# Expert-output stores to the slot table moved from the sync engine to the scalar engine, with a new landing count

A Trainium2 kernel in raw Bass, reviewed for correctness before it was run.

## The reference

~~~python
import numpy as np
import jax
import jax.numpy as jnp
def _softmax(x, axis=-1):
    return jax.nn.softmax(x, axis=axis)
def _gelu(x):
    return jax.nn.gelu(x, approximate=True)
def _silu(x):
    return jax.nn.silu(x)
def _sigmoid(x):
    return jax.nn.sigmoid(x)
def _layernorm(x, axis=-1, eps=1e-05):
    m = jnp.mean(x, axis=axis, keepdims=True)
    v = jnp.var(x, axis=axis, keepdims=True)
    return (x - m) / jnp.sqrt(v + eps)
def _scatter_add(tgt, idx, src, axis=0):
    return tgt.at[idx].add(src)
def _segment_sum(src, seg, n):
    return jax.ops.segment_sum(src, seg, n)
kernel_name = 'mk_macaron_d1_jaxref_r8_19df3a'
def setup_inputs(seed: int=0):
    np.random.seed(seed)
    _w = jnp.asarray
    def _L0_attn_setup():
        import jax, jax.numpy as jnp
        import numpy as np
        EMBED = 256
        HEADS = 16
        HEAD_DIM = EMBED // HEADS
        CHUNK = 128
        BASE = 10000.0
        EPS = 1e-06
        def _alibi_log_decay(h):
            slopes = 2.0 ** (-8.0 * (jnp.arange(h, dtype=jnp.float32) + 1.0) / h)
            return -slopes
        def _lrpe_rotate(x):
            b, n, h, d = x.shape
            half = d // 2
            theta = BASE ** (-2.0 * jnp.arange(half, dtype=jnp.float32) / d)
            ang = jnp.arange(n, dtype=jnp.float32)[:, None] * theta[None, :]
            cos = jnp.cos(ang)[None, :, None, :]
            sin = jnp.sin(ang)[None, :, None, :]
            x1, x2 = (x[..., :half], x[..., half:])
            return jnp.concatenate([x1 * cos - x2 * sin, x1 * sin + x2 * cos], axis=-1)
        def _lightning_attn(q, k, v, log_lam):
            b, n, h, d = q.shape
            C = CHUNK
            nc = n // C
            qc = q.reshape(b, nc, C, h, d).transpose(1, 0, 2, 3, 4)
            kc = k.reshape(b, nc, C, h, d).transpose(1, 0, 2, 3, 4)
            vc = v.reshape(b, nc, C, h, d).transpose(1, 0, 2, 3, 4)
            i = jnp.arange(C, dtype=jnp.float32)
            diff = i[:, None] - i[None, :]
            D = jnp.where(diff[None] >= 0, jnp.exp(log_lam[:, None, None] * diff[None]), 0.0)
            decay_q = jnp.exp(log_lam[None, :] * (i[:, None] + 1.0))
            decay_k = jnp.exp(log_lam[None, :] * (C - 1.0 - i[:, None]))
            lam_C = jnp.exp(log_lam * C)
            def step(S, qkv):
                qi, ki, vi = qkv
                scores = jnp.einsum('bthd,bshd->bhts', qi, ki) * D[None]
                o_intra = jnp.einsum('bhts,bshd->bthd', scores, vi)
                o_inter = jnp.einsum('bthd,bhde->bthe', qi * decay_q[None, :, :, None], S)
                S_new = lam_C[None, :, None, None] * S + jnp.einsum('bshd,bshe->bhde', ki * decay_k[None, :, :, None], vi)
                return (S_new, o_intra + o_inter)
            S0 = jnp.zeros((b, h, d, d), q.dtype)
            _, o = jax.lax.scan(step, S0, (qc, kc, vc))
            return o.transpose(1, 0, 2, 3, 4).reshape(b, n, h, d)
        def _gated_group_rmsnorm(o, gate, weight):
            b, n, d = o.shape
            x = o * jax.nn.sigmoid(gate)
            xg = x.reshape(b, n, HEADS, HEAD_DIM)
            ms = jnp.mean(xg * xg, axis=-1, keepdims=True)
            xg = xg * jax.lax.rsqrt(ms + EPS)
            return xg.reshape(b, n, d) * weight
        key = jax.random.key(seed)
        ks = jax.random.split(key, 8)
        b, n, d = (2, 256, EMBED)
        std = 0.02
        return {'x': jax.random.normal(ks[0], (b, n, d), jnp.float32), 'Wq': jax.random.normal(ks[1], (d, d), jnp.float32) * std, 'Wk': jax.random.normal(ks[2], (d, d), jnp.float32) * std, 'Wv': jax.random.normal(ks[3], (d, d), jnp.float32) * std, 'Wo': jax.random.normal(ks[4], (d, d), jnp.float32) * std, 'Wg1': jax.random.normal(ks[5], (d, HEAD_DIM), jnp.float32) * std, 'Wg2': jax.random.normal(ks[6], (HEAD_DIM, d), jnp.float32) * std, 'norm_weight': jnp.ones((d,), jnp.float32)}
    _L0_attn_in = _L0_attn_setup()
    def _L0_ffn_setup():
        import jax, jax.numpy as jnp
        import numpy as np
        N_GROUP = 8
        TOPK_GROUP = 3
        TOP_K = 6
        ROUTED_SCALE = 1.0
        key = jax.random.key(seed)
        ks = jax.random.split(key, 8)
        B, S, H, I, E = (2, 256, 256, 128, 32)
        SI = 2 * I
        s = 0.02
        return {'hidden_states': jax.random.normal(ks[0], (B, S, H), jnp.float32), 'gate_weight': jax.random.normal(ks[1], (E, H), jnp.float32) * s, 'w1': jax.random.normal(ks[2], (E, I, H), jnp.float32) * s, 'w2': jax.random.normal(ks[3], (E, H, I), jnp.float32) * s, 'w3': jax.random.normal(ks[4], (E, I, H), jnp.float32) * s, 'sw1': jax.random.normal(ks[5], (SI, H), jnp.float32) * s, 'sw2': jax.random.normal(ks[6], (H, SI), jnp.float32) * s, 'sw3': jax.random.normal(ks[7], (SI, H), jnp.float32) * s}
    _L0_ffn_in = _L0_ffn_setup()
    _d = {'L0_attn_x': _L0_attn_in['x'], 'L0_attn_Wq': _L0_attn_in['Wq'], 'L0_attn_Wk': _L0_attn_in['Wk'], 'L0_attn_Wv': _L0_attn_in['Wv'], 'L0_attn_Wo': _L0_attn_in['Wo'], 'L0_attn_Wg1': _L0_attn_in['Wg1'], 'L0_attn_Wg2': _L0_attn_in['Wg2'], 'L0_attn_norm_weight': _L0_attn_in['norm_weight'], 'L0_ffn_gate_weight': _L0_ffn_in['gate_weight'], 'L0_ffn_w1': _L0_ffn_in['w1'], 'L0_ffn_w2': _L0_ffn_in['w2'], 'L0_ffn_w3': _L0_ffn_in['w3'], 'L0_ffn_sw1': _L0_ffn_in['sw1'], 'L0_ffn_sw2': _L0_ffn_in['sw2'], 'L0_ffn_sw3': _L0_ffn_in['sw3']}
    _x0 = _d['L0_attn_x']
    _d['L0_attn_x'] = jax.random.normal(jax.random.fold_in(jax.random.key(seed), 1), (2, 1024, 256), dtype=_x0.dtype)
    del _x0
    return _d
def reference(L0_attn_x, L0_attn_Wq, L0_attn_Wk, L0_attn_Wv, L0_attn_Wo, L0_attn_Wg1, L0_attn_Wg2, L0_attn_norm_weight, L0_ffn_gate_weight, L0_ffn_w1, L0_ffn_w2, L0_ffn_w3, L0_ffn_sw1, L0_ffn_sw2, L0_ffn_sw3):
    def _L0_attn_ref(x, Wq, Wk, Wv, Wo, Wg1, Wg2, norm_weight):
        import jax, jax.numpy as jnp
        import numpy as np
        EMBED = 256
        HEADS = 16
        HEAD_DIM = EMBED // HEADS
        CHUNK = 128
        BASE = 10000.0
        EPS = 1e-06
        def _alibi_log_decay(h):
            slopes = 2.0 ** (-8.0 * (jnp.arange(h, dtype=jnp.float32) + 1.0) / h)
            return -slopes
        def _lrpe_rotate(x):
            b, n, h, d = x.shape
            half = d // 2
            theta = BASE ** (-2.0 * jnp.arange(half, dtype=jnp.float32) / d)
            ang = jnp.arange(n, dtype=jnp.float32)[:, None] * theta[None, :]
            cos = jnp.cos(ang)[None, :, None, :]
            sin = jnp.sin(ang)[None, :, None, :]
            x1, x2 = (x[..., :half], x[..., half:])
            return jnp.concatenate([x1 * cos - x2 * sin, x1 * sin + x2 * cos], axis=-1)
        def _lightning_attn(q, k, v, log_lam):
            b, n, h, d = q.shape
            C = CHUNK
            nc = n // C
            qc = q.reshape(b, nc, C, h, d).transpose(1, 0, 2, 3, 4)
            kc = k.reshape(b, nc, C, h, d).transpose(1, 0, 2, 3, 4)
            vc = v.reshape(b, nc, C, h, d).transpose(1, 0, 2, 3, 4)
            i = jnp.arange(C, dtype=jnp.float32)
            diff = i[:, None] - i[None, :]
            D = jnp.where(diff[None] >= 0, jnp.exp(log_lam[:, None, None] * diff[None]), 0.0)
            decay_q = jnp.exp(log_lam[None, :] * (i[:, None] + 1.0))
            decay_k = jnp.exp(log_lam[None, :] * (C - 1.0 - i[:, None]))
            lam_C = jnp.exp(log_lam * C)
            def step(S, qkv):
                qi, ki, vi = qkv
                scores = jnp.einsum('bthd,bshd->bhts', qi, ki) * D[None]
                o_intra = jnp.einsum('bhts,bshd->bthd', scores, vi)
                o_inter = jnp.einsum('bthd,bhde->bthe', qi * decay_q[None, :, :, None], S)
                S_new = lam_C[None, :, None, None] * S + jnp.einsum('bshd,bshe->bhde', ki * decay_k[None, :, :, None], vi)
                return (S_new, o_intra + o_inter)
            S0 = jnp.zeros((b, h, d, d), q.dtype)
            _, o = jax.lax.scan(step, S0, (qc, kc, vc))
            return o.transpose(1, 0, 2, 3, 4).reshape(b, n, h, d)
        def _gated_group_rmsnorm(o, gate, weight):
            b, n, d = o.shape
            x = o * jax.nn.sigmoid(gate)
            xg = x.reshape(b, n, HEADS, HEAD_DIM)
            ms = jnp.mean(xg * xg, axis=-1, keepdims=True)
            xg = xg * jax.lax.rsqrt(ms + EPS)
            return xg.reshape(b, n, d) * weight
        b, n, d = x.shape
        q = (x @ Wq).reshape(b, n, HEADS, HEAD_DIM)
        k = (x @ Wk).reshape(b, n, HEADS, HEAD_DIM)
        v = (x @ Wv).reshape(b, n, HEADS, HEAD_DIM)
        q = jax.nn.silu(q)
        k = jax.nn.silu(k)
        q = _lrpe_rotate(q)
        k = _lrpe_rotate(k)
        log_lam = _alibi_log_decay(HEADS)
        o = _lightning_attn(q, k, v, log_lam).reshape(b, n, d)
        gate = x @ Wg1 @ Wg2
        o = _gated_group_rmsnorm(o, gate, norm_weight)
        return o @ Wo
    def _L0_ffn_ref(hidden_states, gate_weight, w1, w2, w3, sw1, sw2, sw3):
        import jax, jax.numpy as jnp
        import numpy as np
        N_GROUP = 8
        TOPK_GROUP = 3
        TOP_K = 6
        ROUTED_SCALE = 1.0
        B, S, H = hidden_states.shape
        x = hidden_states.reshape(-1, H)
        T = x.shape[0]
        E = gate_weight.shape[0]
        logits = x.astype(jnp.float32) @ gate_weight.astype(jnp.float32).T
        scores = jax.nn.softmax(logits, axis=-1)
        per_group = E // N_GROUP
        group_scores = scores.reshape(T, N_GROUP, per_group).max(axis=-1)
        _, group_idx = jax.lax.top_k(group_scores, TOPK_GROUP)
        group_mask = jax.nn.one_hot(group_idx, N_GROUP, dtype=scores.dtype).sum(axis=1)
        score_mask = jnp.repeat(group_mask, per_group, axis=1)
        tmp_scores = jnp.where(score_mask > 0, scores, 0.0)
        topk_weight, topk_idx = jax.lax.top_k(tmp_scores, TOP_K)
        topk_weight = topk_weight / (topk_weight.sum(axis=-1, keepdims=True) + 1e-20)
        topk_weight = topk_weight * ROUTED_SCALE
        combine = jnp.zeros((T, E), scores.dtype).at[jnp.arange(T)[:, None], topk_idx].add(topk_weight)
        def body(acc, ws):
            ew1, ew2, ew3, ce = ws
            h = jax.nn.silu(x @ ew1.T) * (x @ ew3.T)
            return (acc + ce[:, None] * (h @ ew2.T), None)
        y, _ = jax.lax.scan(body, jnp.zeros_like(x), (w1, w2, w3, combine.T))
        shared = jax.nn.silu(x @ sw1.T) * (x @ sw3.T) @ sw2.T
        return (y + shared).reshape(B, S, H)
    x = L0_attn_x
    x = x + 0.5 * _L0_ffn_ref(_layernorm(x, axis=-1), L0_ffn_gate_weight, L0_ffn_w1, L0_ffn_w2, L0_ffn_w3, L0_ffn_sw1, L0_ffn_sw2, L0_ffn_sw3)
    x = x + _L0_attn_ref(_layernorm(x, axis=-1), L0_attn_Wq, L0_attn_Wk, L0_attn_Wv, L0_attn_Wo, L0_attn_Wg1, L0_attn_Wg2, L0_attn_norm_weight)
    x = x + 0.5 * _L0_ffn_ref(_layernorm(x, axis=-1), L0_ffn_gate_weight, L0_ffn_w1, L0_ffn_w2, L0_ffn_w3, L0_ffn_sw1, L0_ffn_sw2, L0_ffn_sw3)
    return x
_drawn_inputs = setup_inputs
def setup_inputs(seed=0):
    import zlib
    import numpy as np
    out = dict(_drawn_inputs(seed))
    spreads = {'L0_attn_norm_weight': (1.0, 0.2)}
    factors = {'L0_attn_Wg1': 8.0,
     'L0_attn_Wg2': 8.0,
     'L0_ffn_gate_weight': 8.0,
     'L0_ffn_w1': 8.0,
     'L0_ffn_w2': 8.0,
     'L0_ffn_w3': 8.0,
     'L0_ffn_sw1': 3.466,
     'L0_ffn_sw2': 3.456,
     'L0_ffn_sw3': 3.446}
    for name, (base, spread) in spreads.items():
        noise = np.random.default_rng([zlib.crc32(name.encode()), seed]).standard_normal(out[name].shape)
        drawn = base * np.exp(spread * noise) if base else spread * noise
        out[name] = jnp.asarray(drawn.astype(out[name].dtype))
    for name, factor in factors.items():
        out[name] = (out[name] * factor).astype(out[name].dtype)
    return out
~~~

## The kernel before

This version passed the check below.

Parts that the change does not touch are left out, as marked.

~~~python
import itertools
import numpy as np
import concourse.bass as bass
from concourse import mybir
from contextlib import ExitStack
F32 = mybir.dt.float32
F16 = mybir.dt.float16
I32 = mybir.dt.int32
ALU = mybir.AluOpType
ACT = mybir.ActivationFunctionType
AX = mybir.AxisListType
P = 128
B, N, H = 2, 1024, 256
T = B * N
NT = T // P
KC = H // P
E, I = 32, 128
NG, TOPG, TOPK = 8, 3, 6
EG = E // NG
SI = 256
HEADS, HD = 16, 16
HC = P // HD
CH = N // P
ST = (T * TOPK + E * (P - 1)) // P
ST += ST % 2
NQ = ST // 2
NB = T * TOPK // P
NP = NB // 2
RR = 36
SPAN = (RR + 1) * P
LN_EPS, RMS_EPS = 1e-5, 1e-6
WE = KC * 2 * I
WG = EG * WE
RX = 8
EDGE = 8
AHEAD = 4
FILLS, FILL = 6, 8
EARLY = 2
GONE = 6
REST = TOPK - EARLY
ADDS = REST + EARLY - 1
RY = 2
RA = 2 * RY
KEEP = 28
RO = 4
PADG, PADE = 2 * NG - TOPG, E + 8 - TOPK
TB, KS = 512, SI // P
QKV = 3 * H
SLOT = 48
SPARE = 32
RB = 2
NOW, LATE = (0, 2), (1, 3)
# ... lines 53 to 60 left out
CONST, CONST_W = constant_layout()
OWN, OWN_W = CONST["odd"][0], CONST_W - CONST["odd"][0]
def begun(value):
    return not isinstance(value, int) or value > 0
def last_of(value, most):
    return min(value, most) if isinstance(value, int) else value
def hold(eng, sem, value, held):
    eng.wait_ge(sem, value)
    eng.sem_inc(held, 1)
class Chain:
    def __init__(self, eng, sem):
# ... lines 72 to 76 left out
    def loop(self, turns, steps, body, start=0):
        before = self.n
        with self.eng.Fori(start, start + turns) as it:
            self.n, self.k = it * steps + (before - start * steps), 0
            body(it)
            assert self.k == steps, (self.k, steps)
        self.n = before + turns * steps
def program(nc, x_in, w13_in, w2_in, gate_in, sw13_in, sw2_in, wqkv_in, wg1_in, wg2_in, wo_in, nw_in,
            const_in, turn_in, out, table, y_table, columns_table):
    ctx = ExitStack()
    with ctx:
        def sb(name, shape, dt=F32):
            return ctx.enter_context(nc.sbuf_tensor(name, shape, dt))
        def sem(name):
            return ctx.enter_context(nc.semaphore(name))
        bank = [ctx.enter_context(nc.psum_tensor(f"bank{i}", [P, 512], F32)) for i in range(8)]
# ... lines 93 to 101 left out
        s_c, s_big, s_shared = sem("s_c"), sem("s_big"), sem("s_shared")
        s_held, s_half, s_fill = sem("s_held"), sem("s_half"), sem("s_fill")
        s_again = [sem(f"s_again{n}") for n in range(T // TB)]
        s_rows, s_yst = [sem(f"s_rows{u}") for u in range(RX)], [sem(f"s_yst{u}") for u in range(RY)]
        e_xp, e_in, e_xt, e_h, e_s, e_g, e_gp, e_gt, e_yp, e_y = (
            sem(f"e_{n}") for n in ("xp", "in", "xt", "h", "s", "g", "gp", "gt", "yp", "y"))
        ch, chp = Chain(nc.vector, sem("s_ch")), Chain(nc.gpsimd, sem("s_chp"))
# ... lines 109 to 121 left out
        N_BIG = NG + NG // 2
# ... lines 123 to 134 left out
        def ffn(f):
            with ExitStack() as mem:
                combine, share = (mem.enter_context(nc.sbuf_tensor(f"{n}_{f}", [P, NT * TOPK], dt))
                                  for n, dt in (("combine", I32), ("share", F32)))
                ring, sw13, sw2 = (mem.enter_context(nc.sbuf_tensor(f"{n}_{f}", [P, width], F32)) for n, width in (
                    ("ring", KC * SPAN), ("sw13", KC * 2 * SI), ("sw2", KS * H)))
                if f == 0:
# ... lines 142 to 145 left out
                    back_ok = [ctx.enter_context(nc.semaphore(f"a_back{b}")) for b in range(RB)]
                    def gather_rows(j, b):
                        for k in range(REST):
                            col = (j // B + b * CH) * TOPK + k
                            nc.gpsimd.indirect_dma_start(
                                out=back[j % RB][:, k * H:(k + 1) * H], out_offset=None, in_=y_table,
                                in_offset=bass.IndirectOffsetOnAxis(ap=combine[:, col:col + 1], axis=0)
                            ).then_inc(back_ok[j % RB], 16)
                    all_there, shared = moe(f, combine, share, ring, area, sw13, sw2)
                    attention(share, back, back_ok, gather_rows, all_there, shared, area, sw13, sw2, staged, ring)
                else:
                    moe(f, combine, share, ring, None, sw13, sw2)
        def moe(f, combine, share, ring, area, sw13, sw2):
            with ExitStack() as mem:
                def sb(name, shape, dt=F32):
                    return mem.enter_context(nc.sbuf_tensor(f"{name}_{f}", shape, dt))
                def sem(name):
                    return ctx.enter_context(nc.semaphore(f"{name}_{f}"))
# ... lines 164 to 172 left out
                at = list(itertools.accumulate([0, P, 2 * P, P, E, E, E, E, E, E, 6 * NT, NT * 8, W6, W6,
                                                P // 2, P // 2, W6 // 2, W6 // 2]))
                ones, own, most, start, end, few, count, first_row, pad, st, top_slot, *others = (
                    mids[:, a:b] for a, b in itertools.pairwise(at))
                inti, intj = (a.bitcast(I32) for a in others[:2])
# ... lines 178 to 182 left out
                else:
                    y = [sb(f"ey{u}", [P, 4 * H]) for u in range(RY)]
                    products = GONE * WE
                    s1, *gTs = [w13[:, products + n * KS * TB:products + (n + 1) * KS * TB] for n in range(3)]
                    spare = (NB % RR + 1) * P
                    again = [ring[:, a:a + KC * TB] for a in (spare, spare + KC * TB, SPAN + spare, 0)]
                    returned = [back[:, i * H:(i + 1) * H] for i in range(KEEP)] + spared
                slots, which = sb("slots", [P, NB], I32), sb("which", [P, 2 * ST], I32)
                last_of_column = sb("lastcol", [P, 1], I32)
                top = sb("top", [P, NT * 8])
# ... lines 193 to 195 left out
                red, red2 = sb("red", [P, NT]), sb("red2", [P, NT])
                low, first_token, lap = sb("low", [P, NG - TOPG]), sb("first_token", [P, 1]), sb("lap", [P, 2])
                msk16 = back[:, NT * H + 3 * E16:NT * H + 3 * E16 + E16 // 2].bitcast(F16) if f else sb("msk16", [P, E16], F16)
                parts, taken = [], 0
# ... lines 200 to 216 left out
                s_last = [sem(f"s_last{q}") for q in range(4)] if f else []
                s_there, s_add = sem("s_there"), sem("s_add")
                s_out, s_here = (sem("s_out"), None) if f else (None, sem("s_here"))
                bT, bPos, bL, bIdx = bank[0:2], bank[1], bank[2], bank[3]
                bS, bYs = (bank[0:4], bank[4:8]) if f else (bank[4:8], (bank[0], bank[2], bank[6], bank[7]))
                its = range(T // TB) if f else NOW
                bX, bH, bG, bY = bank[0:2], bank[2:4], bank[4:6], bank[6:8]
                done, read = f * NQ, f * NP
                def v3(ap, k):
                    return ap.rearrange("p (t k) -> p t k", k=k)
# ... lines 227 to 232 left out
                with nc.Block() as block:
                    @block.sync
                    def _(sp):
                        if f == 0:
                            load_small(sp)
                        sp.dma_start(sw13[:, :], sw13_in).then_inc(s_shared, 16)
                        sp.dma_start(sw2[:, :], sw2_in).then_inc(s_shared, 16)
                        tables = table.rearrange("(q t p) h -> q p t h", q=4, p=P)
                        for q in range(4):
                            sp.wait_ge(s_xn, (q + 1) * NT // 4)
                            sp.dma_start(tables[q], xn[:, q * NT // 4 * H:(q + 1) * NT // 4 * H].rearrange(
                                "p (t h) -> p t h", h=H)).then_inc(s_st, 16)
                        if f == 1:
                            sp.wait_ge(s_xt, NT)
                            sp.dma_start(columns_table, xnT[:, :]).then_inc(s_st, 16)
                        if f == 0:
                            sp.wait_ge(s_xt, NT)
                            sp.dma_start(
                                columns_table[:, 0:KC * len(LATE) * TB].rearrange("p (k i t) -> p k i t", k=KC, t=TB),
                                xnT[:, :].rearrange("p (k i t) -> p k i t", k=KC, t=TB)[:, :, LATE[0]::2, :]).then_inc(s_st, 16)
                            load_experts(sp)
                            sp.wait_ge(s_big, N_BIG * 16)
                        def store(it, u):
                            m = it * RY + u
                            sp.wait_ge(e_y, done + m * 2 + 2)
                            sp.dma_start(y_table.rearrange("(p t) h -> p t h", t=ST)[:, bass.ds(m * 4, 4), :],
                                         y[u].rearrange("p (t h) -> p t h", h=H)).then_inc(s_yst[u], 16)
                            if f == 1 or u > 0:
                                sp.wait_ge(s_yst[(u - 1) % RY], (it + f * (NQ // 2 // RY) + (u > 0)) * 16)
                            else:
                                sp.wait_ge(s_yst[(u - 1) % RY], it * 16)
                            sp.sem_inc(s_there, 4)
                        turns = NQ // 2 // RY - 2
                        if f == 0:
                            with sp.Fori(0, FILLS) as it:
                                sp.dma_start(
                                    y_table.rearrange("(p t) h -> p t h", t=ST)[:, bass.ds(it * FILL + ST - FILLS * FILL, FILL), :],
                                    w13[:, 0:FILL * H].rearrange("p (t h) -> p t h", h=H)).then_inc(s_fill, 16)
                                for u in range(RY):
                                    store(it, u)
                            sp.wait_ge(s_fill, FILLS * 16)
                        with sp.Fori(0 if f else FILLS, turns) as it:
                            for u in range(RY):
                                store(it, u)
                        sp.wait_ge(e_h, done + NQ - EDGE)
                        if f == 0:
                            sp.dma_start(area[:, 0:KC * len(LATE) * TB], columns_table[:, 0:KC * len(LATE) * TB]
                                         ).then_inc(s_here, 16)
                        else:
                            stored = columns_table.rearrange("p (k i t) -> p i k t", k=KC, t=TB)
                            for it in range(T // TB):
                                sp.dma_start(again[it].rearrange("p (k t) -> p k t", k=KC), stored[:, it]).then_inc(s_again[it], 16)
                        for it in range(turns, turns + 2):
                            for u in range(RY):
                                store(it, u)
                        for u in range(RY):
                            sp.wait_ge(s_yst[u], (f + 1) * (NQ // 2 // RY) * 16)
                        sp.sem_inc(s_there, 4)
                        if f == 1:
                            outs = out.rearrange("(q t p) h -> q p t h", q=4, p=P)
                            w = NT * H // 4
                            for q in range(4):
                                sp.wait_ge(s_add, (TOPK - 1) * NT + (q + 1) * NT // 4)
                                sp.dma_start(outs[q], x[:, q * w:(q + 1) * w].rearrange("p (t h) -> p t h", h=H)
                                             ).then_inc(s_out, 16)
                            sp.wait_ge(s_out, 4 * 16)
                    @block.gpsimd
                    def _(pool):
                        if f == 0:
                            nc.gpsimd.memset(half[:, :], -0.5).then_inc(s_half, 1)
                            chp(nc.gpsimd.memset(eps_ln[:, :], LN_EPS))
                        def sentinels():
                            for k in range(NG - TOPG):
                                value = -3.1e38 - 5e36 * k
                                nc.gpsimd.memset(low[:, k:k + 1], value)
                                last = nc.gpsimd.memset(v3(group, PADG)[:, :, NG + k:NG + k + 1], value)
# ... lines 309 to 315 left out
                        for k in range(NT // 2):
                            pool.wait_ge(s_var, 2 * k + 2)
                            inverse_root(chp, rs[:, 2 * k:2 * k + 2], v3(mv[:, :], 2)[:, 2 * k:2 * k + 2, 1], s_rstd)
                            if f == 1 and k == 1:
                                sentinels()
                        pool.wait_ge(s_st, 80)
                        pool.wait_ge(s_slots, 1)
                        for q in range(NP):
                            if f == 0 and AHEAD <= q < EDGE + RX + AHEAD:
                                pool.wait_ge(e_xp, q - AHEAD - max(0, q - EDGE - AHEAD) // EDGE + 1)
                            elif AHEAD <= q < EDGE + AHEAD:
                                pool.wait_ge(e_xp, read + q - AHEAD + 1)
                            elif q >= RX:
                                pool.wait_ge(e_xp, read + q - RX + 1)
                            for a in range(2):
                                t = 2 * q + a
                                pool.indirect_dma_start(
                                    out=rows[q % RX][:, a * H:(a + 1) * H], out_offset=None, in_=table,
                                    in_offset=bass.IndirectOffsetOnAxis(ap=slots[:, t:t + 1], axis=0)
                                ).then_inc(s_rows[q % RX], 16)
                        def stored(k):
                            end = pool.value_load(last_of_column[k:k + 1, 0:1], min_val=1, max_val=ST)
                            hold(pool, s_there, end + 4, s_held)
                        pool.wait_ge(s_known, 2)
                        pool.wait_ge(e_xp, read + NP)
                        for n in range(columns):
                            k = TOPK - 1 - n
                            stored(k)
                            for i in range(NT):
                                g = n * NT + i
                                if g == (KEEP if f else NT):
                                    pool.wait_ge(e_h, done + GONE * NT // 2)
                                    pool.wait_ge(e_yp, done + GONE * NT // 2)
                                if g >= len(returned):
                                    pool.wait_ge(s_add, g - len(returned) + 1)
                                pool.indirect_dma_start(
                                    out=returned[g % len(returned)], out_offset=None, in_=y_table,
                                    in_offset=bass.IndirectOffsetOnAxis(
                                        ap=combine[:, i * TOPK + k:i * TOPK + k + 1], axis=0)
                                ).then_inc(s_back[n] if n < TOPK - 1 else s_last[i // 4], 16)
                    @block.scalar
                    def _(act):
# ... lines 358 to 381 left out
                        if f == 0:
                            silu(0)
                        exponentials()
                        for i in range(NT):
                            numbered(i)
                            if f == 0 and i == 2:
                                silu(1)
                        def gate(q, u):
                            act.wait_ge(e_h, done + q + 1)
                            if begun(q - 1):
                                act.wait_ge(e_g, done + q - 1)
                            nc.scalar.activation(two(es[u % 2][:, :]), part(u, 0), ACT.Silu).then_inc(e_s, 1)
                        def output(q, u, lap):
                            act.wait_ge(e_yp, done + q + 1)
                            stored = (f * (NQ // RA) + lap) * 16
                            if u % 2 == 0 and begun(stored):
                                act.wait_ge(s_yst[u // 2], stored)
                            nc.scalar.copy(y[u // 2][:, u % 2 * 2 * H:(u % 2 + 1) * 2 * H], bY[u % 2][:, :]).then_inc(e_y, 1)
                        def columns_of(t, n):
                            _, values = nc.values_load_multi_w_load_instructions(
                                which[0:1, bass.ds(t + ST, n)], engines=[mybir.EngineType.Activation], min_val=0,
                                max_val=RR * P - 1, skip_runtime_bounds_check_because="within the ring")
                            return list(values)
                        def tile_columns(q, u, column):
                            act.wait_ge(e_in, done + q + 1)
                            if begun(q - 1):
                                act.wait_ge(e_h, done + q - 1)
                            for a in range(2):
                                last = nc.scalar.copy(xt[u % 2][:, a * H:(a + 1) * H].rearrange("p (k i) -> p k i", k=KC),
                                                      blocks[:, :, bass.ds(column[a], P)])
                            last.then_inc(e_xt, 1)
                        def pairs(q0, lap, n=RA, first=False, more=True):
                            column = columns_of(q0 * 2 + 2, 2 * n if more else 2 * n - 2)
                            for i in range(n):
                                if i < n - 1 or more:
                                    tile_columns(q0 + i + 1, i + 1, column[2 * i:2 * i + 2])
                                gate(q0 + i, i)
                                if i > 1 or not first:
                                    output(q0 + i - 2, (i - 2) % RA, lap - (i < 2))
                        act.wait_ge(s_known, 1)
                        tile_columns(0, 0, columns_of(0, 2))
                        pairs(0, 0, first=True)
                        with act.Fori(0, NQ // RA - 2) as it:
                            pairs(it * RA + RA, it + 1)
                        pairs(NQ - RA, NQ // RA - 1, more=False)
                        for u in range(2):
                            output(NQ - 2 + u, RA - 2 + u, NQ // RA - 1)
                        if f == 1:
                            for it in range(T // TB):
                                silu(it)
                    @block.vector
                    def _(dve):
                        def stats(i):
                            if f == 0 and i % 4 == 0:
                                dve.wait_ge(s_x[i // 4], 16)
                            ch(nc.vector.bn_stats(st[:, 6 * i:6 * i + 6], x[:, i * H:(i + 1) * H]))
                            dve.sem_inc(s_held, 1)
                            nc.vector.bn_aggr(mv[:, 2 * i:2 * i + 2], st[:, 6 * i:6 * i + 6]).then_inc(s_var, 1)
                        def norm(i):
                            if i % 2 == 0:
                                dve.wait_ge(s_rstd, i // 2 + 1)
                            nc.vector.tensor_scalar(xn[:, i * H:(i + 1) * H], x[:, i * H:(i + 1) * H],
# ... lines 444 to 493 left out
                        ch(nc.vector.scalar_tensor_tensor(first_row[:, :], first_row[:, :], 1.0, count[:, :], ALU.add, ALU.subtract))
                        ch(nc.vector.tensor_tensor_scan(end[:, :], ones[:, 0:E], inti[:, 0:E], 0.0, ALU.mult, ALU.add))
                        ch(nc.vector.scalar_tensor_tensor(start[:, :], end[:, :], 1.0, inti[:, 0:E], ALU.add, ALU.subtract))
                        ch(nc.vector.tensor_tensor(pad[:, :], start[:, :], first_row[:, :], ALU.subtract))
                        ch(nc.vector.tensor_tensor(count[:, :], inti[:, 0:E], count[:, :], ALU.subtract))
                        ch(nc.vector.tensor_scalar(few[:, :], end[:, :], first_token[:, :], None, ALU.is_le))
                        ch(nc.vector.tensor_reduce(red[:, 0:1], few[:, :], AX.X, ALU.add))
                        ch(nc.vector.tensor_scalar(red[:, 0:1], red[:, 0:1], float(E - 1), None, ALU.min))
# ... lines 502 to 537 left out
                        for n in range(1, NB // RR + 1):
                            ch(nc.vector.tensor_scalar(lap[:, n - 1:n], tile_start, float(n * RR * P), float(RR * P),
                                                       ALU.is_ge, ALU.mult))
                        for n in range(1, NB // RR + 1):
                            ch(nc.vector.tensor_tensor(tile_start, tile_start, lap[:, n - 1:n], ALU.subtract))
                        nc.vector.tensor_scalar(own[:, P:2 * P], ident, tile_start, None, ALU.mult).then_inc(s_own, 1)
                        dve.wait_ge(s_idx, NT)
                        nc.vector.tensor_scalar(slots[:, :], bIdx[:, 0:NB], -1.0, None, ALU.add).then_inc(s_slots, 1)
                        dve.wait_ge(s_which, 1)
                        nc.vector.tensor_copy(which[:, :], bPos[:, 0:2 * ST]).then_inc(s_known, 1)
                        dve.wait_ge(s_e, 1)
                        ch(nc.vector.scalar_tensor_tensor(v3(equal[:, :], E), v3(place[:, :], E), 0.0,
# ... lines 550 to 556 left out
                        digits(top_slot[:, :])
                        nc.vector.scalar_tensor_tensor(combine[:, :], lo16[:, :], float(ST), hi16[:, :], ALU.mult, ALU.add)
                        dve.wait_ge(s_which, 2)
                        ch(nc.vector.tensor_reduce(red[:, 0:1], bIdx[:, 0:P], AX.X, ALU.max))
# ... lines 561 to 572 left out
                        def copy_in(q, u, at):
                            dve.wait_ge(e_xp, read + q + 1)
                            if begun(q - 1):
                                dve.wait_ge(e_xt, done + q - 1)
                            new = bX[u % 2][:, :].rearrange("p (a k i) -> p k a i", a=2, k=KC)
                            last = nc.vector.tensor_copy(
                                blocks[:, :, bass.ds(at, 2 * P)].rearrange("p k (a i) -> p k a i", a=2), new)
                            if isinstance(q, int) and q and q % (RR // 2) == 0:
                                last = nc.vector.tensor_copy(blocks[:, :, RR * P:SPAN], new[:, :, 0])
                            last.then_inc(e_in, 1)
                        def multiply(q, u):
                            dve.wait_ge(e_s, done + q + 1)
                            if begun(q - 1):
                                dve.wait_ge(e_gp, done + q - 1)
                            nc.vector.tensor_tensor(two(eg[u % 2][:, :]), two(es[u % 2][:, :]), part(u, 1), ALU.mult
                                                    ).then_inc(e_g, 1)
                        def copy_mid(q, u):
                            dve.wait_ge(e_gp, done + q + 1)
                            if begun(q - 1):
                                dve.wait_ge(e_yp, done + q - 1)
                            nc.vector.tensor_copy(egT[u % 2][:, :], bG[u % 2][:, 0:2 * P]).then_inc(e_gt, 1)
                        def weights():
# ... lines 595 to 607 left out
                        def add_row(n, i, before, shared):
# ... lines 609 to 617 left out
                            nc.vector.scalar_tensor_tensor(
                                x[:, i * H:(i + 1) * H], returned[g % len(returned)], share[:, i * TOPK + k:i * TOPK + k + 1],
                                x[:, i * H:(i + 1) * H], ALU.mult, ALU.add).then_inc(s_add, 1)
                        def pairs(q0, n, at=None, first=False):
                            for i in range(n):
                                q = q0 + i
# ... lines 624 to 674 left out
                    def _(pe):
# ... lines 676 to 757 left out
                        pe.wait_ge(s_own, 1)
                        nc.tensor.matmul(bPos[:, 0:2 * ST], ones[:, 0:P], own[:, 0:2 * ST], start=True, stop=True).then_inc(s_which, 1)
                        pe.wait_ge(s_slots, 1)
                        pe.wait_ge(s_own, 2)
# ... lines 762 to 766 left out
                        def experts_of(t, n):
                            _, values = nc.values_load_multi_w_load_instructions(
                                which[0:1, bass.ds(t, n)], engines=[mybir.EngineType.PE], min_val=0, max_val=E - 1,
                                skip_runtime_bounds_check_because="at most the last expert")
                            return list(values)
                        def transpose_in(q, u, lap):
                            pe.wait_ge(s_rows[u], (f * (NP // RX) + lap + 1) * 32)
                            if begun(q - 1):
                                pe.wait_ge(e_in, done + q - 1)
                            for a in range(2):
                                for k in range(KC):
# ... lines 778 to 780 left out
                        def up(q, u, expert):
                            pe.wait_ge(e_xt, done + q + 1)
                            if begun(q - 1):
                                pe.wait_ge(e_g, done + q - 1)
                            for a in range(2):
                                for k in range(KC):
                                    last = nc.tensor.matmul(
                                        bH[u % 2][:, a * 2 * I:(a + 1) * 2 * I],
                                        xt[u % 2][:, a * H + k * P:a * H + (k + 1) * P],
                                        w13[:, bass.ds(expert[a] * WE + k * 2 * I, 2 * I)],
                                        start=(k == 0), stop=(k == KC - 1))
                            last.then_inc(e_h, 1)
                        def transpose_mid(q, u):
                            pe.wait_ge(e_g, done + q + 1)
                            if begun(q - 1):
                                pe.wait_ge(e_gt, done + q - 1)
                            for a in range(2):
                                last = nc.tensor.transpose(bG[u % 2][:, a * P:(a + 1) * P], eg[u % 2][:, a * I:(a + 1) * I], ident)
                            last.then_inc(e_gp, 1)
                        def down(q, u, expert):
                            pe.wait_ge(e_gt, done + q + 1)
                            if begun(q - 1):
                                pe.wait_ge(e_y, done + q - 1)
                            for a in range(2):
                                last = nc.tensor.matmul(bY[u % 2][:, a * H:(a + 1) * H], egT[u % 2][:, a * I:(a + 1) * I],
                                                        w2[:, bass.ds(expert[a] * H, H)], start=True, stop=True)
                            last.then_inc(e_yp, 1)
                        def pairs(q0, lap, n=RX, more=True, first=False):
                            known = {} if first else {i - 4: v for i, v in enumerate(experts_of(q0 * 2 - 4, 4))}
                            for i in range(n):
                                q = q0 + i
                                if more and not (isinstance(q, int) and q + 2 >= NP):
                                    transpose_in(q + 2, (i + 2) % RX, lap + (i + 2) // RX)
                                if i % 4 == 0:
                                    known.update((2 * i + a, v) for a, v in enumerate(experts_of(q * 2, 8)))
                                if first and i == 1:
                                    pe.wait_ge(s_known, 2)
                                up(q, i, [known[2 * i], known[2 * i + 1]])
                                if i or not first:
                                    transpose_mid(q - 1, i + 1)
                                if first and i == 2 and f == 0:
                                    pe.wait_ge(s_yc, 2 * len(its))
                                if i > 1 or not first:
                                    down(q - 2, i, [known[2 * i - 4], known[2 * i - 3]])
                            return known
# ... lines 826 to 828 left out
                        pe.wait_ge(s_big, (N_BIG + 2 * f) * 16)
                        pairs(0, 0, first=True)
                        with pe.Fori(0, NP // RX - 2) as it:
                            pairs(it * RX + RX, it + 1)
                        pairs(NP - RX, NP // RX - 1)
                        with pe.Fori(0, (NQ - NP) // 4) as it:
                            pairs(it * 4 + NP, 0, n=4, more=False)
                        known = experts_of(NQ * 2 - 4, 4)
                        transpose_mid(NQ - 1, NQ - 1)
                        down(NQ - 2, NQ - 2, known[0:2])
                        down(NQ - 1, NQ - 1, known[2:4])
                        if f == 0:
                            pe.wait_ge(s_here, 16)
                            pe.wait_ge(e_in, NP)
                            late_products(area, sw13, 0, 0).then_inc(s_h, 1)
                        if f == 1:
                            shared_in(0)
                            pe.wait_ge(e_y, done + NQ)
                            for it in range(1, T // TB):
                                shared_in(it)
# ... lines 849 to 851 left out
                            results(7)
                return s_there, (s_h, s_si, s_g, s_y, s_yc)
        def attention(share, back, back_ok, gather_rows, all_there, shared, area, sw13, sw2, staged, ring):
            with ExitStack() as mem:
                def sb(name, shape, dt=F32):
                    return mem.enter_context(nc.sbuf_tensor(f"{name}_a", shape, dt))
                def pair(name, width, rows=P):
                    return [sb(f"{name}{b}", [rows, width]) for b in range(B)]
                def sem(name):
                    return ctx.enter_context(nc.semaphore(f"a_{name}"))
# ... lines 862 to 906 left out
                STEPS = range(1, NT + 2)
# ... lines 908 to 911 left out
                with nc.Block() as block:
# ... lines 913 to 938 left out
                    def _(pool):
                        def swapped(j, b):
                            n = j // B
                            pool.wait_ge(silu_ok, j + 1)
                            pool.wait_ge(turn_ok[n % 2], (n // 2 + 1) * 16)
                            if j:
                                pool.wait_ge(rot_ok, j)
                            swap_half(nc.gpsimd, n, 0).then_inc(swap_ok, 1)
                        def roots(j):
                            if not -4 <= j < NT:
                                return
                            at = roots_of(j)
                            pool.wait_ge(var_ok, last_of(j + 5, NT))
                            if j >= 0:
                                pool.wait_ge(eps_ok, j + 1)
                            if j > 1:
                                pool.wait_ge(wide_ok, j - 1)
                            if j > -3:
                                pool.wait_ge(xn_ok, last_of(j + 3, NT))
                                pool.wait_ge(shift_ok, last_of(j + 3, NT))
                            nc.gpsimd.tensor_tensor(root[j % 2][:, at], power[j % 2][:, at],
                                                    half[:, 0:1].broadcast_to([P, at.stop - at.start]), ALU.pow
                                                    ).then_inc(root_ok, 1)
                        pool.wait_ge(all_there, ST + 4)
                        for j in range(RB):
                            gather_rows(j, j % B)
                        for j in range(RB - 5, NT + 2):
                            roots(j - 1)
                            if j + 5 < NT:
                                pool.wait_ge(add_ok, (j + 5 - RB + 1) * ADDS)
                                gather_rows(j + 5, (j + 5) % B)
                            if j > -2:
                                at(swapped, j + 2)
                    @block.tensor
                    def _(pe):
                        def late_in(n, half):
                            if n:
                                pe.wait_ge(late_g if half else late_si, H0 + n)
                            late_products(area, sw13, n, half).then_inc(late_h, 1)
                        def late_results(v):
                            pe.wait_ge(late_g, H0 + v // 2 + 1)
                            for i in (2 * v % 4, 2 * v % 4 + 1):
# ... lines 981 to 1424 left out
def constants():
# ... lines 1426 to 1429 left out
    values = {
        "ident": np.eye(P), "before": (p[:, None] < p[None, :]), "iota": np.tile(p, (P, 1)),
# ... lines 1432 to 1458 left out
def kernel(**inputs):
# ... lines 1460 to 1482 left out
    args = [nc.dram_tensor("in_" + k, v.shape, F32, kind="ExternalInput").ap() for k, v in arrays.items()]
    args.append(nc.dram_tensor("out_x", (T, H), F32, kind="ExternalOutput").ap())
    args.append(nc.dram_tensor("token_table", (T, H), F32, kind="Internal").ap())
    args.append(nc.dram_tensor("slot_table", (ST * P, H), F32, kind="Internal").ap())
    args.append(nc.dram_tensor("token_columns", (P, KC * T), F32, kind="Internal").ap())
# ... lines 1488 to 1491 left out
~~~

## The change

The scalar engine, which copies each expert result out of PSUM into `y`, now also issues the DMA that stores `y` into `y_table`, so the store no longer waits for a hop to the sync engine. The sync engine keeps the fills and only counts stores that have landed, adding 4 to `s_there` per store. Because a count now means landed rather than issued, the readers wait for `end` and `ST` instead of `end + 4` and `ST + 4`. The scalar loop is split in the first FFN so that it waits for the fills before it stores into the columns they cover.

~~~diff
--- before.py
+++ after.py
@@ -251,30 +251,23 @@
                                 columns_table[:, 0:KC * len(LATE) * TB].rearrange("p (k i t) -> p k i t", k=KC, t=TB),
                                 xnT[:, :].rearrange("p (k i t) -> p k i t", k=KC, t=TB)[:, :, LATE[0]::2, :]).then_inc(s_st, 16)
                             load_experts(sp)
                             sp.wait_ge(s_big, N_BIG * 16)
-                        def store(it, u):
-                            m = it * RY + u
-                            sp.wait_ge(e_y, done + m * 2 + 2)
-                            sp.dma_start(y_table.rearrange("(p t) h -> p t h", t=ST)[:, bass.ds(m * 4, 4), :],
-                                         y[u].rearrange("p (t h) -> p t h", h=H)).then_inc(s_yst[u], 16)
-                            if f == 1 or u > 0:
-                                sp.wait_ge(s_yst[(u - 1) % RY], (it + f * (NQ // 2 // RY) + (u > 0)) * 16)
-                            else:
-                                sp.wait_ge(s_yst[(u - 1) % RY], it * 16)
+                        def landed(it, u):
+                            sp.wait_ge(s_yst[u], (it + f * (NQ // 2 // RY) + 1) * 16)
                             sp.sem_inc(s_there, 4)
                         turns = NQ // 2 // RY - 2
                         if f == 0:
                             with sp.Fori(0, FILLS) as it:
                                 sp.dma_start(
                                     y_table.rearrange("(p t) h -> p t h", t=ST)[:, bass.ds(it * FILL + ST - FILLS * FILL, FILL), :],
                                     w13[:, 0:FILL * H].rearrange("p (t h) -> p t h", h=H)).then_inc(s_fill, 16)
                                 for u in range(RY):
-                                    store(it, u)
+                                    landed(it, u)
                             sp.wait_ge(s_fill, FILLS * 16)
                         with sp.Fori(0 if f else FILLS, turns) as it:
                             for u in range(RY):
-                                store(it, u)
+                                landed(it, u)
                         sp.wait_ge(e_h, done + NQ - EDGE)
                         if f == 0:
                             sp.dma_start(area[:, 0:KC * len(LATE) * TB], columns_table[:, 0:KC * len(LATE) * TB]
                                          ).then_inc(s_here, 16)
@@ -283,12 +276,9 @@
                             for it in range(T // TB):
                                 sp.dma_start(again[it].rearrange("p (k t) -> p k t", k=KC), stored[:, it]).then_inc(s_again[it], 16)
                         for it in range(turns, turns + 2):
                             for u in range(RY):
-                                store(it, u)
-                        for u in range(RY):
-                            sp.wait_ge(s_yst[u], (f + 1) * (NQ // 2 // RY) * 16)
-                        sp.sem_inc(s_there, 4)
+                                landed(it, u)
                         if f == 1:
                             outs = out.rearrange("(q t p) h -> q p t h", q=4, p=P)
                             w = NT * H // 4
                             for q in range(4):
@@ -334,9 +324,9 @@
                                     in_offset=bass.IndirectOffsetOnAxis(ap=slots[:, t:t + 1], axis=0)
                                 ).then_inc(s_rows[q % RX], 16)
                         def stored(k):
                             end = pool.value_load(last_of_column[k:k + 1, 0:1], min_val=1, max_val=ST)
-                            hold(pool, s_there, end + 4, s_held)
+                            hold(pool, s_there, end, s_held)
                         pool.wait_ge(s_known, 2)
                         pool.wait_ge(e_xp, read + NP)
                         for n in range(columns):
                             k = TOPK - 1 - n
@@ -396,8 +386,12 @@
                             stored = (f * (NQ // RA) + lap) * 16
                             if u % 2 == 0 and begun(stored):
                                 act.wait_ge(s_yst[u // 2], stored)
                             nc.scalar.copy(y[u // 2][:, u % 2 * 2 * H:(u % 2 + 1) * 2 * H], bY[u % 2][:, :]).then_inc(e_y, 1)
+                            if u % 2:
+                                act.wait_ge(e_y, done + q + 1)
+                                act.dma_start(y_table.rearrange("(p t) h -> p t h", t=ST)[:, bass.ds((lap * RY + u // 2) * 4, 4), :],
+                                              y[u // 2].rearrange("p (t h) -> p t h", h=H)).then_inc(s_yst[u // 2], 16)
                         def columns_of(t, n):
                             _, values = nc.values_load_multi_w_load_instructions(
                                 which[0:1, bass.ds(t + ST, n)], engines=[mybir.EngineType.Activation], min_val=0,
                                 max_val=RR * P - 1, skip_runtime_bounds_check_because="within the ring")
@@ -420,10 +414,14 @@
                                     output(q0 + i - 2, (i - 2) % RA, lap - (i < 2))
                         act.wait_ge(s_known, 1)
                         tile_columns(0, 0, columns_of(0, 2))
                         pairs(0, 0, first=True)
-                        with act.Fori(0, NQ // RA - 2) as it:
-                            pairs(it * RA + RA, it + 1)
+                        if f == 0:
+                            with act.Fori(1, FILLS + 2) as it:
+                                pairs(it * RA, it)
+                            act.wait_ge(s_fill, FILLS * 16)
+                        with act.Fori(1 if f else FILLS + 2, NQ // RA - 1) as it:
+                            pairs(it * RA, it)
                         pairs(NQ - RA, NQ // RA - 1, more=False)
                         for u in range(2):
                             output(NQ - 2 + u, RA - 2 + u, NQ // RA - 1)
                         if f == 1:
@@ -958,9 +956,9 @@
                                 pool.wait_ge(shift_ok, last_of(j + 3, NT))
                             nc.gpsimd.tensor_tensor(root[j % 2][:, at], power[j % 2][:, at],
                                                     half[:, 0:1].broadcast_to([P, at.stop - at.start]), ALU.pow
                                                     ).then_inc(root_ok, 1)
-                        pool.wait_ge(all_there, ST + 4)
+                        pool.wait_ge(all_there, ST)
                         for j in range(RB):
                             gather_rows(j, j % B)
                         for j in range(RB - 5, NT + 2):
                             roots(j - 1)
~~~

## The check

The check is the build for the chip, then a run in the instruction-level simulator with its race detector on. The run must end, and the outputs must be finite and agree with the reference within bounds. The ways it can end:

A. it passes
B. a data race: two accesses to the same memory (SBUF, PSUM or DRAM) that nothing orders, a PSUM bank conflict among them
C. a semaphore race: a wait that different increments can meet, or an increment or clear that is not ordered with a wait and can change what the wait sees
D. deadlock or hang: instructions wait on each other for ever, whether the build finds the cycle, the simulator stops, or the run times out
E. NaN or inf turns up in an output or on the way
F. wrong values: finite, but they differ from the reference by more than the check allows
G. a read of memory that was never written or still holds another tile's data, or an access out of bounds
H. the build refuses the kernel: no space, an operand or instruction that the hardware rules do not allow, or a check of the builder such as low-precision accumulation
I. the chip stops the program with an error

## The review, before the run

Sizes: ST = 128, NQ = 64, NP = 48, RY = 2, RA = 4, so there are 32 stores of four columns, 16 per `y` buffer. `turns` = 14.

**Trips and indices.** The scalar loops were `Fori(0, 14)` with `it + 1`. They are now 1..7 and 8..14 for f = 0, and 1..14 for f = 1, with `pairs(it * RA, it)`. Both cover laps 1 to 14.
- `output(q0 + i - 2, (i - 2) % RA, lap - (i < 2))` passes u = 2, 3 with the previous lap, then u = 0, 1 with this lap.
- The stored block is `lap * RY + u // 2`, which equals q // 2 for every odd q. The tail stores q = 62, 63 as block 31, columns 124 to 127. Each of the 32 blocks is stored once.

**`y` written by copy, read by DMA.** `act.wait_ge(e_y, done + q + 1)` stands between the copy and the DMA. Only scalar copies raise `e_y`, one per q, so this value means that both halves have completed. The engine waits on an increment it has already issued, so it cannot block itself.

**`y` used again.** The even copy waits `s_yst[u // 2] >= (f * 16 + lap) * 16`, which is the previous lap's store of that buffer. The odd copy follows in program order. In f = 1, lap 0 waits for 256, the full count of f = 0.

**`s_yst` as a counter.** A new store on one semaphore is issued only after the earlier store reached its full 16, so increments of two DMAs never mix. `landed` waits for `(it + f * 16 + 1) * 16`, reached by exactly one DMA. The scalar engine may run ahead of the sync engine, but the count only rises. The last `landed` calls ask for `(f + 1) * 256`, the same drain as the removed final wait.

**`s_there`.** Before, 4(m + 1) meant 4m columns landed, so `end + 4` was needed. Now 4(m + 1) means 4(m + 1) landed. Both forms give 4·ceil(end / 4) landed columns. The total drops from 132 to 128, and the attention wait drops from `ST + 4` to `ST`.

**Fills against stores in DRAM.** The fills write columns 80 to 127. The first scalar loop ends with q = 29, block 14, columns 56 to 59. `act.wait_ge(s_fill, FILLS * 16)` comes before block 15, and block 20 is the first to touch column 80. So every overlapping store is ordered after the fills.

**Deadlock over the fills.** The sixth fill is issued after `landed(4, 1)`, which needs block 9, meaning q = 19. The scalar engine issues that at it = 5, well before its wait on `s_fill`. No cycle.

**Fill source `w13`.** The fill reads `w13[:, 0:FILL * H]`. Any later reuse of that space in f = 0 is gated on pair counts near 48 or more. Reaching them needs scalar work from it ≥ 11, which is past the `s_fill` wait.

**Sync engine loads.** The `area` and `again` loads still follow `e_h >= done + NQ - EDGE`. They now also follow the landing of block 27, whose issue followed `e_y >= done + 56`. That is no weaker than before.

**Gathers.** The pool reads slots only after `s_there` covers `end`. The later in-flight stores touch higher columns, as they did before.

**Legality.** The DMA shape, dtypes and 128-partition access are unchanged. The Trainium skill's DMA page lets both SP and ACT issue plain DMAs through HWDGE. Numerics do not change.

**Least trusted place.** This is the dynamic DMA inside the scalar loop. Its address comes from `it - True`, and eight loaded column values are live in registers at the same time. `pairs` on the tensor engine holds up to 20 loaded values, and the smallest address at it = 1 is column 4, so neither limit looks close. `hold(pool, s_there, end, s_held)` now passes a loaded value without arithmetic, which should lower like `end + 4`.

Chances: A 0.89, B 0.03, C 0.02, D 0.01, E 0.005, F 0.01, G 0.01, H 0.02, I 0.005.

Forecast: A

## The result

The version passed the check. It also gave the right result on a Trainium2 chip.

## An earlier try

An earlier version of this change failed with a data race:

~~~text
RaceCondition: Single-core race (core 0)
WRITE(slot_table) without proper synchronization with prior op WRITE(slot_table) that updates s_fill to 16, but this WRITE only waited on s_fill >= 0. Both are SDMA packets (numbered per (queue, engine) ring, over the whole run, in the order their producers registered them): prior is packets on HWDGE queue of SP (qSPDynamicHW) engines 0,1,2,3,4,5,6,7,8,9,10,11,12,13,14,15 (#25 on engine 0); current is packets on HWDGE queue of Activation (qActDynamicHW) engines 0,1,2,3,4,5,6,7,8,9,10,11,12,13,14,15 (#20 on engine 0): different DMA queues, and nothing but a waited semaphore orders packets acros [cut]
Prior Instruction I-96 :  SP DMACopy out=[dt.float32@slot_table_set:R[SP_tmp_94][[32768, 128], [1, 2048]], R64[SP_bcreg1_lo:SP_bcreg1_hi]] in=[dt.float32@w13_set:[[16384, 128], [1, 2048]], R64[SP_bcreg1_lo:SP_bcreg1_hi]] queue=qSPDynamicHW mode=Copy oob_is_err=True cce_op=AluOpType.bypass single_packet=False ant_dge_precooked=True  update:S[s_fill]+=16
[cut]
~~~

From that version to this one:

~~~diff
--- before.py
+++ after.py
@@ -409,20 +409,24 @@
                             for i in range(n):
                                 if i < n - 1 or more:
                                     tile_columns(q0 + i + 1, i + 1, column[2 * i:2 * i + 2])
                                 gate(q0 + i, i)
                                 if i > 1 or not first:
                                     output(q0 + i - 2, (i - 2) % RA, lap - (i < 2))
                         act.wait_ge(s_known, 1)
                         tile_columns(0, 0, columns_of(0, 2))
                         pairs(0, 0, first=True)
-                        with act.Fori(0, NQ // RA - 2) as it:
-                            pairs(it * RA + RA, it + 1)
+                        if f == 0:
+                            with act.Fori(1, FILLS + 2) as it:
+                                pairs(it * RA, it)
+                            act.wait_ge(s_fill, FILLS * 16)
+                        with act.Fori(1 if f else FILLS + 2, NQ // RA - 1) as it:
+                            pairs(it * RA, it)
                         pairs(NQ - RA, NQ // RA - 1, more=False)
                         for u in range(2):
                             output(NQ - 2 + u, RA - 2 + u, NQ // RA - 1)
                         if f == 1:
                             for it in range(T // TB):
                                 silu(it)
                     @block.vector
                     def _(dve):
                         def stats(i):
~~~

## Which parts matter

Each of these was run through the same check:

- the change without its part at lines 400 to 400 (from `def columns_of(t, n):`) of the kernel before: deadlocked ("DeadlockException: Deadlock detected! / simulate(): machine quiescent with 6 timeline(s) still parked — deadlock: /   core 0 I-102: parked on SemWait { wait: SyncWait { sync_type: semaphore, id: 118, ant_name: Some("s_yst0"), wait_mode: sem_ge_reg, wait_value: None, wait_reg: Some("SP_tmp_99") }, receive_overhead_ns: 0 }")
- the change without its part at lines 424 to 962 (from `with act.Fori(0, NQ // RA - 2) as it:`) of the kernel before: failed with a data race ("RaceCondition: Single-core race (core 0) / WRITE(slot_table) without proper synchronization with prior op WRITE(slot_table) that updates s_fill to 16, but this WRITE only waited on s_fill >= 0. Both are SDMA packets (numbered per (queue, engine) ring, over the whole run, in the order their producers registered them): prior is packets on HWDGE queue of SP (qSPDynamicHW) engines 0,1,2,3,4,5,6,7,8,9,10,11,12,13,14,15 (#25 on engine 0); current is packets on HWDGE queue of Activation (qActDynamicHW) engines 0,1,2,3,4,5,6,7,8,9,10,11,12,13,14,15 (#20 on engin")

## Why

**Fills against stores.** This is the riskiest place, and the earlier try decides it. Both the fills and the stores write `slot_table`. The fills run on the sync engine's queue and cover columns 80 to 127. The stores now run on the scalar engine's queue, four columns per block, so block 20 is the first to reach column 80.

Before the change one engine issued both, and its own `sp.wait_ge(s_fill, FILLS * 16)` stood between the fills and every store that overlaps them. Once the stores moved, that wait no longer stood before any of the first FFN's stores. The earlier try had no wait on `s_fill` on the scalar engine and failed: "this WRITE only waited on s_fill >= 0". The same race came back when the part from line 424 on was left out.

The cure is `act.wait_ge(s_fill, FILLS * 16)` after `act.Fori(1, FILLS + 2)`. That loop runs trips 1 to 7. Trip 7 outputs q = 26 to 29 and ends with block 14, columns 56 to 59. Block 20 needs q = 41, which is output at trip 10, after the wait.

**The wait must not come too early either.** In code order the sync engine issues the sixth fill after `landed(4, 1)`, which needs block 9, whose odd half is q = 19. The scalar engine issues that store at trip 5. A scalar wait for all six fills placed before trip 5 would wait for a fill that in turn waits for block 9. That placement was not run. As written, trip 5 lies before the wait, so there is no cycle.

**Landing counts.** `landed` waits for `(it + f * (NQ // 2 // RY) + 1) * 16`, which one store of that buffer completes. The next lap's store on the same semaphore is issued only after the even copy has waited `act.wait_ge(s_yst[u // 2], stored)`, so increments of two stores do not mix.

With the store DMA left out, nothing raises `s_yst0`. The run deadlocked with a sync engine wait on it parked, which shows that this store alone feeds the count.

**`s_there`.** In f = 0 the sync engine makes 12 + 16 + 4 = 32 increments of 4, so the total is 128 = `ST`. The attention wait on `ST` and the gather wait on `end`, at most 128, can both be met. Left at `ST + 4`, the attention wait would ask for 132 and never pass. Left at `end + 4`, the gather wait would hang only for `end` above 124. Neither was run alone: the run without lines 424 to 962 also restored `ST + 4`, but the race came first.

**`y` between copy and DMA.** `act.wait_ge(e_y, done + q + 1)` waits for both halves to complete. In the printed code only scalar copies raise `e_y`, once per q. Without it the DMA could read `y` before the copy had finished. Not run.

**Not settled.** No run isolates the `e_y` wait, the two changed counts or the exact loop boundary. The reuse of `w13` as fill source in the first FFN rests partly on lines left out above; the passing run is the evidence there.

## On a chip

This version also gave the right result on a Trainium2 chip, which shows one timing only. The Trainium skill's DMA page names the waited completion semaphore as the ordering that a kernel author has between DMAs; sharing an engine or a queue is no substitute. An unordered pair like the earlier try's could therefore come out right on a chip if the fill happens to land long before the store; no chip run of that try is shown.

## The review in hindsight

The forecast was right. The deciding step was "Fills against stores in DRAM". It listed the columns the fills write, found block 14 as the last store before `act.wait_ge(s_fill, FILLS * 16)` and block 20 as the first to overlap, and closed the race that the earlier try shows. "Deadlock over the fills" checked the other side of the same wait with correct trip numbers.

The review named as least trusted "the dynamic DMA inside the scalar loop", for its address and its registers, and judged that neither limit looked close; the passing run agrees. The shown runs put the danger of this change in the ordering between two queues, which the review had already worked out from the code: without the split loop the kernel races.

## What to carry to other kernels

When a DMA moves from one issuing engine to another, list every wait that stood before it in the old engine's program and find its counterpart in the new one. A wait left behind on the old engine does not by itself order the moved DMA. Then check that the added wait is late enough not to block the work its own producer waits for, and early enough to precede the first overlapping write, counting both in trips.
